# A change to a kernel

A Trainium2 kernel in raw Bass. Each change is traced through the code before it is run; then its result is given, and at the end why.

## The kernel

This version passes the check below. Parts that the changes do not touch are left out, as marked.

~~~python
def gnn_program(nc, x, src, dst, edge_weight, W, W1, b1, gamma, beta, W2, b2, out):
    from contextlib import ExitStack
    import concourse.bass as bass
    from concourse import mybir
    F32, F32R, I32 = mybir.dt.float32, mybir.dt.float32r, mybir.dt.int32
    ALU = mybir.AluOpType
    ACT = mybir.ActivationFunctionType
    P = 128
    N, D = x.shape
    E = src.shape[0]
    HID = W1.shape[1]
    KB = D // P
    MB = HID // P
    EPS = 1e-5
    QUAD = 4
    COLS = -(-E // (P * QUAD)) * QUAD
    GROUPS = COLS // QUAD
    FULL_EDGE_ROWS = E // COLS
    LAST_EDGES = E - FULL_EDGE_ROWS * COLS
    assert FULL_EDGE_ROWS == P - 1
    DUMP_ROWS = P * QUAD
    AHEAD = 4
    ROWS = 4
    CHUNK = P * ROWS
    FULL_CHUNKS = N // CHUNK
    TAIL_NODES = N - FULL_CHUNKS * CHUNK
    TAIL_ROWS = 3
    TAIL_P = TAIL_NODES // TAIL_ROWS
    assert TAIL_P * TAIL_ROWS == TAIL_NODES and TAIL_P <= P and TAIL_P % 16 == 0
    CHUNKS = FULL_CHUNKS + 1
    assert CHUNKS == 2 * GROUPS
    ZERO_PIECES = 40
    ZERO_LEN = N * D // ZERO_PIECES // P
    assert ZERO_PIECES * P * ZERO_LEN == N * D and ZERO_LEN >= DUMP_ROWS * D // P and ZERO_PIECES + AHEAD + 1 <= GROUPS
    COPY_PIECES = 10
    COPY_PARTS = 400
    assert N * D % (COPY_PIECES * COPY_PARTS) == 0
    x1_table = nc.dram_tensor("x1_table", (N + DUMP_ROWS, D), F32, kind="Internal").ap()
    agg_table = nc.dram_tensor("agg_table", (N + DUMP_ROWS, D), F32, kind="Internal").ap()
    def full_chunks(table):
        return table[0:FULL_CHUNKS * CHUNK, :].rearrange("(c p j) d -> c p (j d)", p=P, j=ROWS)
    def tail_chunk(table):
        return table[FULL_CHUNKS * CHUNK:N, :].rearrange("(p j) d -> p (j d)", j=TAIL_ROWS)
    with ExitStack() as ctx:
        def sb(name, shape, dt=F32):
            return ctx.enter_context(nc.sbuf_tensor(name, shape, dt))
        def sem(name):
            return ctx.enter_context(nc.semaphore(name))
# ... lines 49 to 53 left out
        before = sb("before", [P, P])
        gather_ids = [sb(f"gather_ids{i}", [P, COLS], I32) for i in range(2)]
        target_ids = [sb(f"target_ids{i}", [P, COLS], I32) for i in range(2)]
        dump_ids = sb("dump_ids", [P, COLS], I32)
        weights = sb("weights", [P, COLS])
        edge_info = [sb(f"edge_info{i}", [P, GROUPS, 3 * QUAD]) for i in range(2)]
        info_now = [sb(f"info_now{s}", [P, 3 * QUAD]) for s in range(AHEAD)]
        gather_now = [sb(f"gather_now{s}", [P, QUAD], I32) for s in range(AHEAD)]
        scatter_now = [sb(f"scatter_now{s}", [P, QUAD], I32) for s in range(AHEAD)]
        row_norm = [sb(f"row_norm{s}", [P, 2, QUAD]) for s in range(2)]
        row_stats = sb("row_stats", [P, QUAD, 6])
# ... lines 65 to 74 left out
        w_rows = sb("w_rows", [P, KB, D])
        wT_hi = sb("wT_hi", [P, KB, D], F32R)
        wT_lo = sb("wT_lo", [P, KB, D], F32R)
        w1_f = sb("w1_f", [P, KB, HID])
        w1_hi = sb("w1_hi", [P, KB, HID], F32R)
        w1_lo = sb("w1_lo", [P, KB, HID], F32R)
        w2_f = sb("w2_f", [P, MB, D])
        w2_hl = sb("w2_hl", [P, MB, 2, D], F32R)
        b2_bc = sb("b2_bc", [P, D])
        hid_vec = sb("hid_vec", [P, 3, MB])
        b1_v, gamma_v, beta_v = (hid_vec[:, i, :] for i in range(3))
        gram0 = sb("gram0", [P, 2 * D])
        gram_sum = sb("gram_sum", [P, D])
        gram1 = sb("gram1", [P, D + P])
        mu_row = sb("mu_row", [P, D])
        mu_col = sb("mu_col", [P, KB])
        cov = [sb(f"cov{k}", [P, D]) for k in range(KB)]
        w1_cov = w2_f[:, :, :].rearrange("p m d -> p (m d)").rearrange("p (k n) -> p k n", k=KB)
        bn_scale = sb("bn_scale", [P, MB])
        bn_std = sb("bn_std", [P, MB])
        bn_bias = sb("bn_bias", [P, MB])
        bn_mean = sb("bn_mean", [P, MB])
        def carve(arena, start, *shape):
            size = 1
            for n in shape:
                size *= n
            names = "abc"[:len(shape)]
            flat = arena[:, start:start + size]
            tile = flat.rearrange(f"p ({' '.join(names)}) -> p {' '.join(names)}", **dict(zip(names, shape))) if len(shape) > 1 else flat
            return tile, start + size
        def carve_all(arena, *shapes):
            tiles, at = [], 0
            for shape in shapes:
                tile, at = carve(arena, at, *shape)
                tiles.append(tile)
            return tiles
        ARENA = 9728
        ARENA_R = 11264
        arena = sb("arena", [P, ARENA])
        arena_r = sb("arena_r", [P, ARENA_R], F32R)
        LOADS = 4
        x1_in = [sb(f"x1_in{s}", [P, ROWS, D]) for s in range(LOADS)]
        edge_tiles = carve_all(arena, *[(QUAD, D)] * (AHEAD + 4), *[(QUAD * P,)] * 3)
        gathered_rows = edge_tiles[0:AHEAD]
        normed = edge_tiles[AHEAD:AHEAD + 2]
        message = edge_tiles[AHEAD + 2:AHEAD + 4]
        targets_sb = edge_tiles[AHEAD + 4:AHEAD + 6]
        same0, same1, rows_hi0, rows_hi1, rows_lo0, rows_lo1, summed_hi, summed_lo, same_before0, same_before1 = carve_all(
            arena_r, *[(QUAD, QUAD * P)] * 2, *[(QUAD, D)] * 4, *[(KB, QUAD * P)] * 2, *[(QUAD, P)] * 2)
        rows_hi, rows_lo, same_before = [rows_hi0, rows_hi1], [rows_lo0, rows_lo1], [same_before0, same_before1]
        same = [same0, same1]
        same_diagonal = [arena_r[:, s * QUAD * QUAD * P:][:, 0:QUAD * (QUAD + 1) * P].rearrange(
            "p (a x) -> p a x", a=QUAD)[:, :, 0:P] for s in range(2)]
        node_tiles = carve_all(arena, *[(ROWS, D)] * (LOADS + 4), *[(CHUNK,)] * 2)
        agg_in = node_tiles[0:LOADS]
        relu_ln = node_tiles[LOADS:LOADS + 2]
        h = node_tiles[LOADS + 2:LOADS + 4]
        hid = node_tiles[LOADS + 4:LOADS + 6]
        gram_in = carve_all(arena_r, *[(ROWS, 2, D)] * 2)
        node_r = carve_all(arena_r, *[(KB, CHUNK)] * 2, *[(CHUNK,)] * 8)
        hT_hi, hT_lo = node_r[0:2]
        hid_hi, hid_lo = node_r[2:6], node_r[6:10]
        out_sb = [zeros[:, s * ROWS * D:(s + 1) * ROWS * D].rearrange("p (j d) -> p j d", j=ROWS) for s in range(2)]
        ps_a = ctx.enter_context(nc.psum_tensor("ps_a", [P, 4, 512], F32))
        ps_b = ctx.enter_context(nc.psum_tensor("ps_b", [P, 4, 512], F32))
        counts = ps_a[:, 1, 0:QUAD * 2].rearrange("p (b t) -> p b t", t=2)[:, :, 0]
        ids_blank = sem("ids_blank")
        consts_ready = sem("consts_ready")
        ids_loaded = sem("ids_loaded")
        w_loaded = sem("w_loaded")
        w12_loaded = sem("w12_loaded")
        x1_copied = [sem(f"x1_copied{s}") for s in range(2)]
# ... lines 147 to 152 left out
        pool_gate = sem("pool_gate")
        class Layer:
            def __init__(self, n):
# ... lines 156 to 158 left out
                self.gather_ids = gather_ids[1 - n]
                self.info = edge_info[n]
                self.info_ready = sem(f"info_ready_L{n}")
                self.gather_ready = sem(f"gather_ready_L{n}")
                self.gathered = [sem(f"gathered_L{n}_{s}") for s in range(AHEAD)]
                self.moments_ready = sem(f"moments_ready_L{n}")
                self.std_ready = sem(f"std_ready_L{n}")
                self.norm_ready = sem(f"norm_ready_L{n}")
# ... lines 167 to 198 left out
        w12_split = sem("w12_split")
# ... lines 200 to 216 left out
        class Turn:
            def __init__(self, i, per, base):
                self.i, self.per, self.base = i, per, base
            def __add__(self, d):
                return Turn(self.i, self.per, self.base + d)
            @property
            def n(self):
                return self.i * self.per + self.base if self.per else self.base
            def slot(self, slots):
                assert self.per % slots == 0
                return self.base % slots
            def use(self, slots):
                return self.i * (self.per // slots) + self.base // slots if self.per else self.base // slots
            def n_above(self, least):
                return self.per > 0 or self.base > least
            def below(self, end):
                return self.per > 0 or 0 <= self.base < end
        def turns(eng, total, head, tail, step, loop=None):
            for t in range(head):
                step(Turn(0, 0, t))
            passes = (total - head - tail) // AHEAD
            def body(i):
                for u in range(AHEAD):
                    step(Turn(i, AHEAD, head + u))
            if loop:
                loop(passes, body)
            else:
                with eng.Fori(0, passes) as i:
                    body(i)
            for t in range(head + passes * AHEAD, total):
                step(Turn(0, 0, t))
        assert LOADS == 4
        MAIN_PASSES = (CHUNKS - 1 - 3) // LOADS
        def shape_of(n):
            return (TAIL_P, TAIL_ROWS) if isinstance(n, int) and n == CHUNKS - 1 else (P, ROWS)
        def halves(j):
            return range(0, 2), range(2, j)
        def main_schedule(eng, step, loop=None):
            step(0, 0, 0)
            def body(i):
                for u in range(1, LOADS + 1):
                    step(LOADS * i + u, u % LOADS, i + u // LOADS)
# ... lines 259 to 265 left out
        def chunk_schedule(eng, step, single=2):
# ... lines 267 to 271 left out
        def chunk_of(table, c):
            if isinstance(c, int) and c == CHUNKS - 1:
                return tail_chunk(table)
            return full_chunks(table)[bass.ds(c, 1), :, :].rearrange("c p e -> p (c e)")
        def tile_of(tile, c):
            p, j = shape_of(c)
            return tile[0:p, 0:j, :].rearrange("p j d -> p (j d)")
        @block.sync
        def _(sp):
            sp.sem_inc(out_retired, 2)
            def pieces(table):
                return table[0:N, :].rearrange("n d -> (n d)").rearrange("(i a e) -> i a e", i=COPY_PIECES, a=COPY_PARTS)
            def copy_piece(i):
                if i >= 2:
                    sp.wait_ge(x1_copied[i % 2], 16 * (i // 2))
                sp.dma_start(pieces(x1_table)[i], pieces(x)[i]).then_inc(x1_copied[i % 2], 16)
            copy_piece(0)
            sp.wait_ge(ids_blank, 1)
            def load_edges(tile, ids):
                sp.dma_start(tile[0:FULL_EDGE_ROWS, :],
                             ids[0:FULL_EDGE_ROWS * COLS].rearrange("(p c) -> p c", c=COLS)).then_inc(ids_loaded, 16)
                sp.dma_start(tile[FULL_EDGE_ROWS:P, 0:LAST_EDGES],
                             ids[FULL_EDGE_ROWS * COLS:E].rearrange("(p c) -> p c", p=1)).then_inc(ids_loaded, 16)
            for i, ids in ((1, dst), (0, src)):
                load_edges(gather_ids[i], ids)
                load_edges(target_ids[i], ids)
            load_edges(weights, edge_weight)
            sp.dma_start(w_rows[:, :, :], W.rearrange("(b p) i -> p b i", p=P)).then_inc(w_loaded, 16)
            sp.wait_ge(consts_ready, 1)
            for table in (x1_table, agg_table):
                sp.dma_start(table[N:N + DUMP_ROWS, :].rearrange("(p j) d -> p (j d)", p=P),
                             zeros[:, 0:QUAD * D]).then_inc(dump_zeroed, 16)
            for i in range(1, COPY_PIECES):
                copy_piece(i)
            agg_pieces = agg_table[0:N, :].rearrange("n d -> (n d)").rearrange("(i p e) -> i p e", i=ZERO_PIECES, p=P)
            def zero_piece(i):
                sp.wait_ge(layers[0].normed_ready, i + AHEAD + 2)
                sp.dma_start(agg_pieces[bass.ds(i, 1), :, :].rearrange("i p e -> p (i e)"), zeros[:, :]).then_inc(agg_zeroed, 16)
            def load_w1():
                sp.dma_start(w1_f[:, :, :], W1.rearrange("(k p) n -> p k n", p=P)).then_inc(w12_loaded, 16)
            def load_w2():
                sp.dma_start(w2_f[:, :, :], W2.rearrange("(m p) n -> p m n", p=P)).then_inc(w12_loaded, 16)
            def load_vectors():
                sp.dma_start(b2_bc[:, :], b2.rearrange("(a n) -> a n", a=1).to_broadcast([P, D])).then_inc(w12_loaded, 16)
                with nc.allow_non_contiguous_dma(reason="three vectors of HID values, once"):
                    for i, v in enumerate((b1, gamma, beta)):
                        sp.dma_start(hid_vec[:, i, :], v.rearrange("(m p) -> p m", p=P)).then_inc(w12_loaded, 16)
            BETWEEN = ZERO_PIECES // 4
            for part, load in enumerate((load_w1, load_w2, load_vectors, None)):
                with sp.Fori(part * BETWEEN, (part + 1) * BETWEEN) as i:
                    zero_piece(i)
                if load:
                    load()
            sp.wait_ge(layers[0].retired, GROUPS + AHEAD)
            def load_stats(c, s, k):
                sp.wait_ge(stats_taken, c + 1)
                sp.dma_start(tile_of(x1_in[s], c), chunk_of(x1_table, c)).then_inc(stats_loaded[s], 16)
            chunk_schedule(sp, load_stats)
            sp.wait_ge(stats_taken, CHUNKS + 2)
            def load_gram_x(t):
                s = t.slot(LOADS)
                sp.dma_start(tile_of(x1_in[s], t.n), chunk_of(x1_table, t.n)).then_inc(gram_x_loaded[s], 16)
            def load_gram_agg(t):
                s = t.slot(LOADS)
                sp.dma_start(tile_of(agg_in[s], t.n), chunk_of(agg_table, t.n)).then_inc(gram_a_loaded[s], 16)
            def load_gram(t):
                if t.n_above(LOADS - 1):
                    sp.wait_ge(gram_h, t.n + 1)
                    load_gram_x(t)
                load_gram_agg(t)
# ... lines 342 to 346 left out
            def load_main(n, s):
                sp.dma_start(tile_of(x1_in[s], n), chunk_of(x1_table, n)).then_inc(main_loaded[s], 16)
                sp.dma_start(tile_of(agg_in[s], n), chunk_of(agg_table, n)).then_inc(main_loaded[s], 16)
# ... lines 350 to 359 left out
            STORE_PASSES = (CHUNKS - LOADS - 1) // LOADS
# ... lines 361 to 365 left out
        @block.gpsimd
        def _(pool):
            dump_pattern = [[0, GROUPS], [1, QUAD]]
            for t in (dump_ids, target_ids[0], target_ids[1]):
                pool.iota(t[:, :], pattern=dump_pattern, base=N, channel_multiplier=QUAD)
            pool.memset(gather_ids[0][:, :], 0)
            pool.memset(gather_ids[1][:, :], 0)
            pool.memset(weights[:, :], 0.0).then_inc(ids_blank, 1)
            pool.memset(zeros[:, :], 0.0).then_inc(consts_ready, 1)
            pool.memset(node_moments[:, :, :, :], 1.0)
            pool.memset(eps_col[:, :], EPS)
            pool.memset(ident[:, :], 0.0)
            pool.memset(ones[:, :], 1.0).then_inc(consts_ready, 1)
            pool.wait_ge(consts_ready, 2)
            pool.affine_select(out=ident[:, :], in_=ident[:, :], compare_op=ALU.not_equal, fill=1.0,
                               base=0, pattern=[[-1, P]], channel_multiplier=1)
            pool.affine_select(out=before[:, :], in_=ones[:, :], compare_op=ALU.is_gt, fill=0.0,
                               base=0, pattern=[[1, P]], channel_multiplier=-1).then_inc(consts_ready, 1)
            for l in layers:
                pool.sem_inc(l.retired, AHEAD)
            def gather(l, t):
                s = t.slot(AHEAD)
                for a in range(QUAD):
                    pool.indirect_dma_start(gathered_rows[s][:, a, :], None, l.gather_from,
                                            bass.IndirectOffsetOnAxis(ap=gather_now[s][:, a:a + 1], axis=0)
                                            ).then_inc(l.gathered[s], 16)
            def scatter(l, t):
                for a in range(QUAD):
                    pool.indirect_dma_start(l.scatter_to,
                                            bass.IndirectOffsetOnAxis(ap=scatter_now[t.slot(AHEAD)][:, a:a + 1], axis=0),
                                            message[t.slot(2)][:, a, :], None, compute_op=ALU.add
                                            ).then_inc(l.scattered[t.slot(2)], 16)
            def gather_next(l, t):
                pool.wait_ge(l.gather_ready, t.n + 1)
                pool.wait_ge(l.normed_ready, t.n - AHEAD + 1)
                pool.sem_inc(pool_gate, 1)
                gather(l, t)
            def step(l, t):
                pool.wait_ge(l.scatter_ready, t.n + 3)
                pool.wait_ge(l.message_ready, t.n + 3)
                pool.sem_inc(pool_gate, 1)
                scatter(l, t)
                if (t + (AHEAD + 1)).below(GROUPS):
                    gather_next(l, t + (AHEAD + 1))
                pool.wait_ge(l.scattered[t.slot(2)], (t.use(2) + 1) * (16 * QUAD))
                pool.sem_inc(l.retired, 1)
            for l in layers:
                for g in range(AHEAD):
                    pool.wait_ge(l.gather_ready, g + 1)
                    gather(l, Turn(0, 0, g))
                gather_next(l, Turn(0, 0, AHEAD))
                if l.n == 0:
                    for s in range(2):
                        pool.wait_ge(x1_copied[s], 16 * COPY_PIECES // 2)
                    pool.wait_ge(dump_zeroed, 32)
                else:
                    pool.wait_ge(agg_zeroed, 16 * ZERO_PIECES)
                turns(pool, GROUPS, 2, AHEAD + 1, lambda t: step(l, t))
        @block.scalar
        def _(act):
            act.wait_ge(wT_done, 1)
            act.activation(wT_hi[:, :, :].rearrange("p k o -> p (k o)"), ps_a[:, 0, 0:KB * D], ACT.Copy).then_inc(wT_ready, 1)
            for l in layers:
                act.sem_inc(l.message_ready, 2)
# ... lines 430 to 436 left out
            def std(l, t):
                s = t.slot(2)
                act.wait_ge(l.moments_ready, t.n + 1)
                act.activation(row_std[s][:, :], row_moments[s][:, :, 1], ACT.Sqrt, bias=eps_col[:, :]).then_inc(l.std_ready, 1)
            def norm(l, t):
# ... lines 442 to 445 left out
                if l.n == 1:
                    act.wait_ge(l.message_done, t.n + 1)
                for a in range(QUAD):
                    ins = act.activation(normed[s][:, a, :], gathered_rows[t.slot(AHEAD)][:, a, :], ACT.Relu,
                                         scale=row_norm[s][:, 0, a:a + 1], bias=row_norm[s][:, 1, a:a + 1])
                ins.then_inc(l.normed_ready, 1)
            def weigh(l, t):
                s = t.slot(2)
                act.wait_ge(l.normed_ready, t.n + 1)
                for a in range(QUAD):
                    act.activation(rows_hi[s][:, a, :], normed[s][:, a, :], ACT.Copy,
                                   scale=info_now[t.slot(AHEAD)][:, QUAD + a:QUAD + a + 1]).then_inc(l.rows_hi_ready, 1)
# ... lines 458 to 467 left out
            def edges(l, t):
                if (t + 1).below(GROUPS):
                    take_targets(l, t + 1)
                if (t + -1).below(GROUPS):
                    take_message(l, t + -1)
                if (t + 2).below(GROUPS):
                    std(l, t + 2)
                if l.n == 0 and t.below(GROUPS):
                    take_sums(l, t)
                if l.n == 0 and (t + 1).below(GROUPS):
                    weigh(l, t + 1)
                if (t + 2).below(GROUPS):
                    norm(l, t + 2)
            for l in layers:
                edges(l, Turn(0, 0, -2))
                edges(l, Turn(0, 0, -1))
                turns(act, GROUPS + 1, 1, 3, lambda t: edges(l, t))
            act.wait_ge(stats_done, CHUNKS)
            act.activation(node_std[:, :, :], node_moments[:, :, :, 1], ACT.Sqrt, bias=eps_col[:, :]).then_inc(node_std_ready, 1)
            def relu_norm(c, s, load):
                p, j = shape_of(c)
                for r in range(j):
                    ins = act.activation(relu_ln[s][0:p, r, :], x1_in[load][0:p, r, :], ACT.Relu,
                                         scale=norm_now[s][0:p, 0, r:r + 1], bias=norm_now[s][0:p, 1, r:r + 1])
                return ins
# ... lines 493 to 542 left out
        def _(dve):
            class Chain:
                def __init__(self):
                    self.before, self.n = 0, 0
                def then(self, ins):
                    self.n += 1
                    ins.then_inc(dve_step, 1)
                    return self.n
                def wait(self, number=None):
                    dve.wait_ge(dve_step, self.before + (self.n if number is None else number))
            chain = Chain()
            def looped(count, per, body):
                start = chain.before + chain.n
                with dve.Fori(0, count) as i:
                    chain.before, chain.n = i * per + start, 0
                    body(i)
                    assert chain.n == per, chain.n
                chain.before, chain.n = start + count * per, 0
            dve.wait_ge(ids_loaded, 16 * 10)
            for n in range(2):
                view = lambda t: t[:, :].rearrange("p (g a) -> p g a", a=QUAD)
                chain.then(dve.tensor_copy(edge_info[n][:, :, 0:QUAD], view(target_ids[n])))
                chain.then(dve.tensor_copy(edge_info[n][:, :, QUAD:2 * QUAD], view(weights)))
                chain.then(dve.tensor_copy(edge_info[n][:, :, 2 * QUAD:3 * QUAD], view(dump_ids)))
                chain.wait()
                dve.tensor_tensor(edge_info[n][:, :, 2 * QUAD:3 * QUAD], edge_info[n][:, :, 2 * QUAD:3 * QUAD],
                                  edge_info[n][:, :, 0:QUAD], ALU.subtract).then_inc(info_built, 1)
            dve.wait_ge(info_built, 2)
            def pick_gather(l, t):
                dve.tensor_copy(gather_now[t.slot(AHEAD)][:, :],
                                l.gather_ids[:, bass.ds(t.n * QUAD, QUAD)]).then_inc(l.gather_ready, 1)
            def pick_info(l, t):
                if t.n_above(1):
                    dve.wait_ge(l.scatter_ready, t.n + -1)
                dve.tensor_copy(info_now[t.slot(AHEAD)][:, :],
                                l.info[:, bass.ds(t.n, 1), :].rearrange("p g i -> p (g i)")).then_inc(l.info_ready, 1)
            def row_statistics(l, t):
                dve.wait_ge(l.gathered[t.slot(AHEAD)], (t.use(AHEAD) + 1) * (16 * QUAD))
                for a in range(QUAD):
                    ins = dve.bn_stats(row_stats[:, a, :], gathered_rows[t.slot(AHEAD)][:, a, :])
                return chain.then(ins)
            def row_aggregates(l, t, number):
                chain.wait(number)
                if (t + AHEAD).below(GROUPS):
                    pick_gather(l, t + AHEAD)
                for a in range(QUAD):
                    ins = dve.bn_aggr(row_moments[t.slot(2)][:, a, :], row_stats[:, a, :])
                ins.then_inc(l.moments_ready, 1)
# ... lines 591 to 648 left out
            def keep_aggregates(c, s, number):
                p, j = shape_of(c)
                chain.wait(number)
                dve.tensor_copy(node_moments[0:p, bass.ds(c, 1), 0:j, :].rearrange("p c j t -> p (c j t)"),
                                chunk_moments[s][0:p, 0:j, :].rearrange("p j t -> p (j t)")).then_inc(stats_done, 1)
            def edge_step(l, t):
                here, next1, next2 = (u.below(GROUPS) for u in (t, t + 1, t + 2))
                sums, nodes = here and l.n == 0, here and l.n == 1
                if (t + 3).below(GROUPS):
                    pick_info(l, t + 3)
                if next2:
                    rows = row_statistics(l, t + 2)
                if nodes:
                    nodes0 = node_statistics(t.n * 2, 0, t.n)
                if next1 and l.n == 0:
                    compare(l, t + 1)
                if next2:
                    row_aggregates(l, t + 2, rows)
                if next1 and l.n == 1:
                    compare(l, t + 1)
                if nodes:
                    nodes0 = node_aggregates(t.n * 2, 0, nodes0)
                if next1:
                    compare_before(l, t + 1)
                if nodes:
                    nodes1 = node_statistics(t.n * 2 + 1, 1, t.n)
                if sums:
                    sums_low(l, t, 0)
                if next2:
                    rstd = row_rstd(l, t + 2)
                if nodes:
                    keep_aggregates(t.n * 2, 0, nodes0)
                if sums:
                    sums_low(l, t, 1)
                if here:
                    moved = dump_shift(l, t)
                if nodes:
                    nodes1 = node_aggregates(t.n * 2 + 1, 1, nodes1)
                if next2:
                    row_shift(l, t + 2, rstd)
                if here:
                    scatter_rows(l, t, moved)
                if l.n == 0 and next1:
                    weigh_low(l, t + 1)
                if nodes:
                    keep_aggregates(t.n * 2 + 1, 1, nodes1)
# ... lines 695 to 703 left out
            dve.tensor_tensor(wT_lo[:, :, :].rearrange("p k o -> p (k o)"), ps_a[:, 0, 0:KB * D],
                              wT_hi[:, :, :].rearrange("p k o -> p (k o)").bitcast(F32), ALU.subtract).then_inc(wT_ready, 1)
            EDGE = 3
            NODE = 4
            for l in layers:
                for g in range(AHEAD):
                    pick_gather(l, Turn(0, 0, g))
                if l.n == 1:
                    dve.wait_ge(layers[0].scatter_ready, GROUPS + 2)
                pick_info(l, Turn(0, 0, 0))
                if l.n == 1:
                    dve.wait_ge(w12_loaded, 16 * 6)
                    chain.then(dve.tensor_copy(w1_hi[:, :, :], w1_f[:, :, :]))
                    chain.then(dve.tensor_copy(w2_hl[:, :, 0, :], w2_f[:, :, :]))
                    chain.wait()
                    dve.tensor_tensor(w1_lo[:, :, :], w1_f[:, :, :], w1_hi[:, :, :].bitcast(F32), ALU.subtract)
                    dve.tensor_tensor(w2_hl[:, :, 1, :], w2_f[:, :, :], w2_hl[:, :, 0, :].bitcast(F32),
                                      ALU.subtract).then_inc(w12_split, 1)
                    dve.wait_ge(layers[0].retired, GROUPS + AHEAD)
                edge_step(l, Turn(0, 0, -2))
                edge_step(l, Turn(0, 0, -1))
                turns(dve, GROUPS, 1, AHEAD + 2, lambda t: edge_step(l, t),
                      loop=lambda passes, body: looped(passes, AHEAD * (EDGE + NODE * l.n), body))
            dve.wait_ge(node_std_ready, 1)
            chain.then(dve.reciprocal(node_rstd[:, :, :], node_std[:, :, :]))
            chain.wait()
            chain.then(dve.scalar_tensor_tensor(node_shift[:, :, :], node_moments[:, :, :, 0], -1.0, node_rstd[:, :, :],
                                                ALU.mult, ALU.mult))
            chain.wait()
            def pick_norm(c, s):
                dve.tensor_copy(norm_now[s][:, 0, :], node_rstd[:, bass.ds(c, 1), :].rearrange("p c j -> p (c j)"))
                dve.tensor_copy(norm_now[s][:, 1, :], node_shift[:, bass.ds(c, 1), :].rearrange("p c j -> p (c j)")).then_inc(norm_picked, 1)
# ... lines 736 to 904 left out
            def edges(l, t):
                if l.n == 0:
                    sum_rows(l, t)
                else:
                    count(l, t)
                    sum_messages(l, t)
                if (t + 2).below(GROUPS):
                    spread(l, t + 2)
                if l.n == 0:
                    count(l, t)
                    multiply(l, t)
# ... lines 916 to 1010 left out
def kernel(x, src, dst, edge_weight, L0_gnn_W, L1_gnn_W1, L1_gnn_b1, L1_gnn_gamma, L1_gnn_beta, L1_gnn_W2, L1_gnn_b2):
# ... lines 1012 to 1019 left out
    aps = {name: nc.dram_tensor(f"in_{name}", arrays[f"in_{name}"].shape,
                                mybir.dt.from_np(arrays[f"in_{name}"].dtype), kind="ExternalInput").ap()
           for name in given}
    out = nc.dram_tensor("out", arrays["in_x"].shape, mybir.dt.float32, kind="ExternalOutput").ap()
# ... lines 1024 to 1027 left out
~~~

## The check

Each version is built for the chip and then run in the instruction-level simulator with its race detector on. The run must end, and the outputs must be finite and agree with the reference within bounds. A version can fail by a data race, a semaphore race, a deadlock, NaN or inf, wrong values, a read of memory that it has not written, or a refusal by the build. The simulator fills memory that was never written with NaN and refuses most reads of bytes that still belong to an earlier tile. The race detector takes semaphore waits and drains, with what follows from them, as order. Queue order serves between TensorE's matmuls and transposes, except in the row-tile case below; on another engine it does not order a compute instruction's write after an earlier compute instruction's read, whatever the distance. It also counts as data races, when nothing orders them, two engines on one PSUM bank and 32-partition quadrant, reads included; two matmuls from different row tiles of one tiling mode into one bank and quadrant; and two Pool instructions in which different Q7 cores both read or both write the same 16 partitions, the cores being counted from each operand's start partition. A wait on an engine's compute instruction covers its earlier compute instructions. Most reads of SBUF or PSUM bytes last written under another tensor's name are refused, padding included.

## Change 1, to the kernel above

~~~diff
--- before.py
+++ after.py
@@ -18,8 +18,13 @@
     FULL_EDGE_ROWS = E // COLS
     LAST_EDGES = E - FULL_EDGE_ROWS * COLS
     assert FULL_EDGE_ROWS == P - 1
+    EVEN_ROWS = FULL_EDGE_ROWS // 16 * 16
+    LOAD_PARTS = 16 * 3
     DUMP_ROWS = P * QUAD
     AHEAD = 4
+    RING = (20, 8)
+    LEAD = (22, 8)
+    SPREAD = GROUPS - 4
     ROWS = 4
     CHUNK = P * ROWS
     FULL_CHUNKS = N // CHUNK
@@ -58,7 +63,6 @@
         weights = sb("weights", [P, COLS])
         edge_info = [sb(f"edge_info{i}", [P, GROUPS, 3 * QUAD]) for i in range(2)]
         info_now = [sb(f"info_now{s}", [P, 3 * QUAD]) for s in range(AHEAD)]
-        gather_now = [sb(f"gather_now{s}", [P, QUAD], I32) for s in range(AHEAD)]
         scatter_now = [sb(f"scatter_now{s}", [P, QUAD], I32) for s in range(AHEAD)]
         row_norm = [sb(f"row_norm{s}", [P, 2, QUAD]) for s in range(2)]
         row_stats = sb("row_stats", [P, QUAD, 6])
@@ -75,21 +79,10 @@
         w_rows = sb("w_rows", [P, KB, D])
         wT_hi = sb("wT_hi", [P, KB, D], F32R)
         wT_lo = sb("wT_lo", [P, KB, D], F32R)
-        w1_f = sb("w1_f", [P, KB, HID])
-        w1_hi = sb("w1_hi", [P, KB, HID], F32R)
-        w1_lo = sb("w1_lo", [P, KB, HID], F32R)
-        w2_f = sb("w2_f", [P, MB, D])
-        w2_hl = sb("w2_hl", [P, MB, 2, D], F32R)
         b2_bc = sb("b2_bc", [P, D])
         hid_vec = sb("hid_vec", [P, 3, MB])
         b1_v, gamma_v, beta_v = (hid_vec[:, i, :] for i in range(3))
-        gram0 = sb("gram0", [P, 2 * D])
-        gram_sum = sb("gram_sum", [P, D])
-        gram1 = sb("gram1", [P, D + P])
-        mu_row = sb("mu_row", [P, D])
         mu_col = sb("mu_col", [P, KB])
-        cov = [sb(f"cov{k}", [P, D]) for k in range(KB)]
-        w1_cov = w2_f[:, :, :].rearrange("p m d -> p (m d)").rearrange("p (k n) -> p k n", k=KB)
         bn_scale = sb("bn_scale", [P, MB])
         bn_std = sb("bn_std", [P, MB])
         bn_bias = sb("bn_bias", [P, MB])
@@ -98,49 +91,65 @@
             size = 1
             for n in shape:
                 size *= n
-            names = "abc"[:len(shape)]
+            names = "abcd"[:len(shape)]
             flat = arena[:, start:start + size]
             tile = flat.rearrange(f"p ({' '.join(names)}) -> p {' '.join(names)}", **dict(zip(names, shape))) if len(shape) > 1 else flat
             return tile, start + size
-        def carve_all(arena, *shapes):
-            tiles, at = [], 0
-            for shape in shapes:
-                tile, at = carve(arena, at, *shape)
-                tiles.append(tile)
-            return tiles
-        ARENA = 9728
-        ARENA_R = 11264
-        arena = sb("arena", [P, ARENA])
-        arena_r = sb("arena_r", [P, ARENA_R], F32R)
+        SLOT = QUAD * D
+        SLOTS = RING[0] + 5
+        arena = sb("arena", [P, SLOTS * SLOT])
+        WEIGHTS_R = 2 * KB * HID + 2 * MB * D
+        arena_r = sb("arena_r", [P, 2 * WEIGHTS_R], F32R)
         LOADS = 4
-        x1_in = [sb(f"x1_in{s}", [P, ROWS, D]) for s in range(LOADS)]
-        edge_tiles = carve_all(arena, *[(QUAD, D)] * (AHEAD + 4), *[(QUAD * P,)] * 3)
-        gathered_rows = edge_tiles[0:AHEAD]
-        normed = edge_tiles[AHEAD:AHEAD + 2]
-        message = edge_tiles[AHEAD + 2:AHEAD + 4]
-        targets_sb = edge_tiles[AHEAD + 4:AHEAD + 6]
-        same0, same1, rows_hi0, rows_hi1, rows_lo0, rows_lo1, summed_hi, summed_lo, same_before0, same_before1 = carve_all(
-            arena_r, *[(QUAD, QUAD * P)] * 2, *[(QUAD, D)] * 4, *[(KB, QUAD * P)] * 2, *[(QUAD, P)] * 2)
-        rows_hi, rows_lo, same_before = [rows_hi0, rows_hi1], [rows_lo0, rows_lo1], [same_before0, same_before1]
-        same = [same0, same1]
-        same_diagonal = [arena_r[:, s * QUAD * QUAD * P:][:, 0:QUAD * (QUAD + 1) * P].rearrange(
+        ring = [carve(arena, s * SLOT, QUAD, D)[0] for s in range(RING[0])]
+        EDGE_AT = RING[0] * SLOT
+        normed = [carve(arena, EDGE_AT + s * SLOT, QUAD, D)[0] for s in range(2)]
+        message = [carve(arena, EDGE_AT + (2 + s) * SLOT, QUAD, D)[0] for s in range(2)]
+        targets_sb = [carve(arena, EDGE_AT + 4 * SLOT + s * QUAD * P, QUAD * P)[0] for s in range(2)]
+        work_r = WEIGHTS_R
+        same = [carve(arena_r, work_r + s * QUAD * QUAD * P, QUAD, QUAD * P)[0] for s in range(2)]
+        same_diagonal = [arena_r[:, work_r + s * QUAD * QUAD * P:][:, 0:QUAD * (QUAD + 1) * P].rearrange(
             "p (a x) -> p a x", a=QUAD)[:, :, 0:P] for s in range(2)]
-        node_tiles = carve_all(arena, *[(ROWS, D)] * (LOADS + 4), *[(CHUNK,)] * 2)
-        agg_in = node_tiles[0:LOADS]
-        relu_ln = node_tiles[LOADS:LOADS + 2]
-        h = node_tiles[LOADS + 2:LOADS + 4]
-        hid = node_tiles[LOADS + 4:LOADS + 6]
-        gram_in = carve_all(arena_r, *[(ROWS, 2, D)] * 2)
-        node_r = carve_all(arena_r, *[(KB, CHUNK)] * 2, *[(CHUNK,)] * 8)
-        hT_hi, hT_lo = node_r[0:2]
-        hid_hi, hid_lo = node_r[2:6], node_r[6:10]
+        before_at = work_r + 2 * QUAD * QUAD * P
+        same_before = [carve(arena_r, before_at + s * QUAD * P, QUAD, P)[0] for s in range(2)]
+        sums_at = before_at + 2 * QUAD * P
+        summed_hi, summed_lo = (carve(arena_r, sums_at + s * KB * QUAD * P, KB, QUAD * P)[0] for s in range(2))
+        assert sums_at + 2 * KB * QUAD * P + SLOT <= 2 * WEIGHTS_R and 3 * SLOT <= WEIGHTS_R
+        rows_hi = [carve(arena_r, at, QUAD, D)[0] for at in (sums_at + 2 * KB * QUAD * P, 0)]
+        rows_lo = [carve(arena_r, at, QUAD, D)[0] for at in (SLOT, 2 * SLOT)]
+        assert RING[1] <= 8 and RING[0] >= 19 and ROWS * D == SLOT
+        agg_in = [carve(arena, s * SLOT, ROWS, D)[0] for s in range(LOADS)]
+        relu_ln = [carve(arena, (4 + s) * SLOT, ROWS, D)[0] for s in range(2)]
+        h = [carve(arena, (6 + s) * SLOT, ROWS, D)[0] for s in range(2)]
+        x1_in = [carve(arena, (8 + s) * SLOT, ROWS, D)[0] for s in range(LOADS)]
+        w1_f = carve(arena, 12 * SLOT, KB, HID)[0]
+        w2_f = carve(arena, 14 * SLOT, MB, D)[0]
+        w1_cov = carve(arena, 14 * SLOT, KB, HID)[0]
+        hid = [carve(arena, 16 * SLOT + s * CHUNK, CHUNK)[0] for s in range(2)]
+        gram0, bn_at = carve(arena, 17 * SLOT, 2 * D)
+        gram1, bn_at = carve(arena, bn_at, D + P)
+        gram_sum, bn_at = carve(arena, bn_at, D)
+        mu_row, bn_at = carve(arena, bn_at, D)
+        cov = [carve(arena, bn_at + k * D, D)[0] for k in range(KB)]
+        assert bn_at + KB * D <= RING[0] * SLOT
+        w1_hi = carve(arena_r, 0, KB, HID)[0]
+        w1_lo = carve(arena_r, KB * HID, KB, HID)[0]
+        w2_hl = carve(arena_r, 2 * KB * HID, MB, 2, D)[0]
+        gram_in = [carve(arena_r, work_r + s * ROWS * 2 * D, ROWS, 2, D)[0] for s in range(2)]
+        node_r = [carve(arena_r, work_r + s * KB * CHUNK, KB, CHUNK)[0] for s in range(2)]
+        hid_at = work_r + 2 * KB * CHUNK
+        hT_hi, hT_lo = node_r
+        hid_hi = [carve(arena_r, hid_at + m * CHUNK, CHUNK)[0] for m in range(4)]
+        hid_lo = [carve(arena_r, hid_at + (4 + m) * CHUNK, CHUNK)[0] for m in range(4)]
         out_sb = [zeros[:, s * ROWS * D:(s + 1) * ROWS * D].rearrange("p (j d) -> p j d", j=ROWS) for s in range(2)]
         ps_a = ctx.enter_context(nc.psum_tensor("ps_a", [P, 4, 512], F32))
         ps_b = ctx.enter_context(nc.psum_tensor("ps_b", [P, 4, 512], F32))
         counts = ps_a[:, 1, 0:QUAD * 2].rearrange("p (b t) -> p b t", t=2)[:, :, 0]
         ids_blank = sem("ids_blank")
         consts_ready = sem("consts_ready")
-        ids_loaded = sem("ids_loaded")
+        dst_loaded = sem("dst_loaded")
+        src_loaded = sem("src_loaded")
+        info_loaded = sem("info_loaded")
         w_loaded = sem("w_loaded")
         w12_loaded = sem("w12_loaded")
         x1_copied = [sem(f"x1_copied{s}") for s in range(2)]
@@ -159,8 +168,9 @@
                 self.gather_ids = gather_ids[1 - n]
                 self.info = edge_info[n]
                 self.info_ready = sem(f"info_ready_L{n}")
-                self.gather_ready = sem(f"gather_ready_L{n}")
-                self.gathered = [sem(f"gathered_L{n}_{s}") for s in range(AHEAD)]
+                self.ring = RING[n]
+                self.lead = LEAD[n]
+                self.gathered = [sem(f"gathered_L{n}_{s}") for s in range(RING[n])]
                 self.moments_ready = sem(f"moments_ready_L{n}")
                 self.std_ready = sem(f"std_ready_L{n}")
                 self.norm_ready = sem(f"norm_ready_L{n}")
@@ -231,19 +241,19 @@
                 return self.per > 0 or self.base > least
             def below(self, end):
                 return self.per > 0 or 0 <= self.base < end
-        def turns(eng, total, head, tail, step, loop=None):
+        def turns(eng, total, head, tail, step, loop=None, per=AHEAD):
             for t in range(head):
                 step(Turn(0, 0, t))
-            passes = (total - head - tail) // AHEAD
+            passes = (total - head - tail) // per
             def body(i):
-                for u in range(AHEAD):
-                    step(Turn(i, AHEAD, head + u))
+                for u in range(per):
+                    step(Turn(i, per, head + u))
             if loop:
                 loop(passes, body)
             else:
                 with eng.Fori(0, passes) as i:
                     body(i)
-            for t in range(head + passes * AHEAD, total):
+            for t in range(head + passes * per, total):
                 step(Turn(0, 0, t))
         assert LOADS == 4
         MAIN_PASSES = (CHUNKS - 1 - 3) // LOADS
@@ -286,22 +296,12 @@
                     sp.wait_ge(x1_copied[i % 2], 16 * (i // 2))
                 sp.dma_start(pieces(x1_table)[i], pieces(x)[i]).then_inc(x1_copied[i % 2], 16)
             copy_piece(0)
-            sp.wait_ge(ids_blank, 1)
-            def load_edges(tile, ids):
-                sp.dma_start(tile[0:FULL_EDGE_ROWS, :],
-                             ids[0:FULL_EDGE_ROWS * COLS].rearrange("(p c) -> p c", c=COLS)).then_inc(ids_loaded, 16)
-                sp.dma_start(tile[FULL_EDGE_ROWS:P, 0:LAST_EDGES],
-                             ids[FULL_EDGE_ROWS * COLS:E].rearrange("(p c) -> p c", p=1)).then_inc(ids_loaded, 16)
-            for i, ids in ((1, dst), (0, src)):
-                load_edges(gather_ids[i], ids)
-                load_edges(target_ids[i], ids)
-            load_edges(weights, edge_weight)
-            sp.dma_start(w_rows[:, :, :], W.rearrange("(b p) i -> p b i", p=P)).then_inc(w_loaded, 16)
+            copy_piece(1)
             sp.wait_ge(consts_ready, 1)
             for table in (x1_table, agg_table):
                 sp.dma_start(table[N:N + DUMP_ROWS, :].rearrange("(p j) d -> p (j d)", p=P),
                              zeros[:, 0:QUAD * D]).then_inc(dump_zeroed, 16)
-            for i in range(1, COPY_PIECES):
+            for i in range(2, COPY_PIECES):
                 copy_piece(i)
             agg_pieces = agg_table[0:N, :].rearrange("n d -> (n d)").rearrange("(i p e) -> i p e", i=ZERO_PIECES, p=P)
             def zero_piece(i):
@@ -316,13 +316,12 @@
                 with nc.allow_non_contiguous_dma(reason="three vectors of HID values, once"):
                     for i, v in enumerate((b1, gamma, beta)):
                         sp.dma_start(hid_vec[:, i, :], v.rearrange("(m p) -> p m", p=P)).then_inc(w12_loaded, 16)
-            BETWEEN = ZERO_PIECES // 4
-            for part, load in enumerate((load_w1, load_w2, load_vectors, None)):
-                with sp.Fori(part * BETWEEN, (part + 1) * BETWEEN) as i:
-                    zero_piece(i)
-                if load:
-                    load()
+            with sp.Fori(0, ZERO_PIECES) as i:
+                zero_piece(i)
+            load_vectors()
             sp.wait_ge(layers[0].retired, GROUPS + AHEAD)
+            load_w1()
+            load_w2()
             def load_stats(c, s, k):
                 sp.wait_ge(stats_taken, c + 1)
                 sp.dma_start(tile_of(x1_in[s], c), chunk_of(x1_table, c)).then_inc(stats_loaded[s], 16)
@@ -366,11 +365,12 @@
         @block.gpsimd
         def _(pool):
             dump_pattern = [[0, GROUPS], [1, QUAD]]
-            for t in (dump_ids, target_ids[0], target_ids[1]):
+            pool.memset(gather_ids[1][:, :], 0).then_inc(ids_blank, 1)
+            for t in (dump_ids, target_ids[0]):
                 pool.iota(t[:, :], pattern=dump_pattern, base=N, channel_multiplier=QUAD)
-            pool.memset(gather_ids[0][:, :], 0)
-            pool.memset(gather_ids[1][:, :], 0)
             pool.memset(weights[:, :], 0.0).then_inc(ids_blank, 1)
+            pool.iota(target_ids[1][:, :], pattern=dump_pattern, base=N, channel_multiplier=QUAD)
+            pool.memset(gather_ids[0][:, :], 0).then_inc(ids_blank, 1)
             pool.memset(zeros[:, :], 0.0).then_inc(consts_ready, 1)
             pool.memset(node_moments[:, :, :, :], 1.0)
             pool.memset(eps_col[:, :], EPS)
@@ -383,46 +383,60 @@
                                base=0, pattern=[[1, P]], channel_multiplier=-1).then_inc(consts_ready, 1)
             for l in layers:
                 pool.sem_inc(l.retired, AHEAD)
-            def gather(l, t):
-                s = t.slot(AHEAD)
-                for a in range(QUAD):
-                    pool.indirect_dma_start(gathered_rows[s][:, a, :], None, l.gather_from,
-                                            bass.IndirectOffsetOnAxis(ap=gather_now[s][:, a:a + 1], axis=0)
-                                            ).then_inc(l.gathered[s], 16)
+            def gather(l, op):
+                g, a = op // QUAD, op % QUAD
+                if a == 0 and g >= l.ring:
+                    pool.wait_ge(l.normed_ready, g - l.ring + 1)
+                    pool.sem_inc(pool_gate, 1)
+                pool.indirect_dma_start(ring[g % l.ring][:, a, :], None, l.gather_from,
+                                        bass.IndirectOffsetOnAxis(ap=l.gather_ids[:, op:op + 1], axis=0)
+                                        ).then_inc(l.gathered[g % l.ring], 16)
             def scatter(l, t):
+                pool.wait_ge(l.scatter_ready, t + 3)
+                pool.wait_ge(l.message_ready, t + 3)
+                pool.sem_inc(pool_gate, 1)
                 for a in range(QUAD):
                     pool.indirect_dma_start(l.scatter_to,
-                                            bass.IndirectOffsetOnAxis(ap=scatter_now[t.slot(AHEAD)][:, a:a + 1], axis=0),
-                                            message[t.slot(2)][:, a, :], None, compute_op=ALU.add
-                                            ).then_inc(l.scattered[t.slot(2)], 16)
-            def gather_next(l, t):
-                pool.wait_ge(l.gather_ready, t.n + 1)
-                pool.wait_ge(l.normed_ready, t.n - AHEAD + 1)
-                pool.sem_inc(pool_gate, 1)
-                gather(l, t)
-            def step(l, t):
-                pool.wait_ge(l.scatter_ready, t.n + 3)
-                pool.wait_ge(l.message_ready, t.n + 3)
-                pool.sem_inc(pool_gate, 1)
-                scatter(l, t)
-                if (t + (AHEAD + 1)).below(GROUPS):
-                    gather_next(l, t + (AHEAD + 1))
-                pool.wait_ge(l.scattered[t.slot(2)], (t.use(2) + 1) * (16 * QUAD))
-                pool.sem_inc(l.retired, 1)
+                                            bass.IndirectOffsetOnAxis(ap=scatter_now[t % AHEAD][:, a:a + 1], axis=0),
+                                            message[t % 2][:, a, :], None, compute_op=ALU.add
+                                            ).then_inc(l.scattered[t % 2], 16)
+            def gathers_before(l, t):
+                return QUAD * l.lead + min(t, SPREAD) * QUAD * (GROUPS - l.lead) // SPREAD
+            pool.wait_ge(ids_blank, 3)
+            pool.wait_ge(dst_loaded, LOAD_PARTS)
             for l in layers:
-                for g in range(AHEAD):
-                    pool.wait_ge(l.gather_ready, g + 1)
-                    gather(l, Turn(0, 0, g))
-                gather_next(l, Turn(0, 0, AHEAD))
+                if l.n == 1:
+                    pool.wait_ge(src_loaded, LOAD_PARTS)
+                for op in range(QUAD * l.lead):
+                    gather(l, op)
                 if l.n == 0:
                     for s in range(2):
                         pool.wait_ge(x1_copied[s], 16 * COPY_PIECES // 2)
                     pool.wait_ge(dump_zeroed, 32)
                 else:
                     pool.wait_ge(agg_zeroed, 16 * ZERO_PIECES)
-                turns(pool, GROUPS, 2, AHEAD + 1, lambda t: step(l, t))
+                for t in range(GROUPS):
+                    scatter(l, t)
+                    if t < GROUPS - 1:
+                        for op in range(gathers_before(l, t), gathers_before(l, t + 1)):
+                            gather(l, op)
+                    pool.wait_ge(l.scattered[t % 2], (t // 2 + 1) * (16 * QUAD))
+                    pool.sem_inc(l.retired, 1)
         @block.scalar
         def _(act):
+            def load_edges(tile, ids, loaded):
+                for p0, p1, cols in ((0, EVEN_ROWS, COLS), (EVEN_ROWS, FULL_EDGE_ROWS, COLS), (FULL_EDGE_ROWS, P, LAST_EDGES)):
+                    act.dma_start(tile[p0:p1, 0:cols], ids[p0 * COLS:p0 * COLS + (p1 - p0) * cols].rearrange(
+                        "(p c) -> p c", c=cols)).then_inc(loaded, 16)
+            act.wait_ge(ids_blank, 1)
+            load_edges(gather_ids[1], dst, dst_loaded)
+            act.wait_ge(ids_blank, 2)
+            load_edges(target_ids[0], src, info_loaded)
+            load_edges(weights, edge_weight, info_loaded)
+            act.dma_start(w_rows[:, :, :], W.rearrange("(b p) i -> p b i", p=P)).then_inc(w_loaded, 16)
+            act.wait_ge(ids_blank, 3)
+            load_edges(target_ids[1], dst, info_loaded)
+            load_edges(gather_ids[0], src, src_loaded)
             act.wait_ge(wT_done, 1)
             act.activation(wT_hi[:, :, :].rearrange("p k o -> p (k o)"), ps_a[:, 0, 0:KB * D], ACT.Copy).then_inc(wT_ready, 1)
             for l in layers:
@@ -446,7 +460,7 @@
                 if l.n == 1:
                     act.wait_ge(l.message_done, t.n + 1)
                 for a in range(QUAD):
-                    ins = act.activation(normed[s][:, a, :], gathered_rows[t.slot(AHEAD)][:, a, :], ACT.Relu,
+                    ins = act.activation(normed[s][:, a, :], ring[t.slot(l.ring)][:, a, :], ACT.Relu,
                                          scale=row_norm[s][:, 0, a:a + 1], bias=row_norm[s][:, 1, a:a + 1])
                 ins.then_inc(l.normed_ready, 1)
             def weigh(l, t):
@@ -481,7 +495,7 @@
             for l in layers:
                 edges(l, Turn(0, 0, -2))
                 edges(l, Turn(0, 0, -1))
-                turns(act, GROUPS + 1, 1, 3, lambda t: edges(l, t))
+                turns(act, GROUPS + 1, 1, 3, lambda t: edges(l, t), per=l.ring)
             act.wait_ge(stats_done, CHUNKS)
             act.activation(node_std[:, :, :], node_moments[:, :, :, 1], ACT.Sqrt, bias=eps_col[:, :]).then_inc(node_std_ready, 1)
             def relu_norm(c, s, load):
@@ -558,7 +572,8 @@
                     body(i)
                     assert chain.n == per, chain.n
                 chain.before, chain.n = start + count * per, 0
-            dve.wait_ge(ids_loaded, 16 * 10)
+            dve.wait_ge(ids_blank, 3)
+            dve.wait_ge(info_loaded, 3 * LOAD_PARTS)
             for n in range(2):
                 view = lambda t: t[:, :].rearrange("p (g a) -> p g a", a=QUAD)
                 chain.then(dve.tensor_copy(edge_info[n][:, :, 0:QUAD], view(target_ids[n])))
@@ -568,23 +583,20 @@
                 dve.tensor_tensor(edge_info[n][:, :, 2 * QUAD:3 * QUAD], edge_info[n][:, :, 2 * QUAD:3 * QUAD],
                                   edge_info[n][:, :, 0:QUAD], ALU.subtract).then_inc(info_built, 1)
             dve.wait_ge(info_built, 2)
-            def pick_gather(l, t):
-                dve.tensor_copy(gather_now[t.slot(AHEAD)][:, :],
-                                l.gather_ids[:, bass.ds(t.n * QUAD, QUAD)]).then_inc(l.gather_ready, 1)
             def pick_info(l, t):
                 if t.n_above(1):
                     dve.wait_ge(l.scatter_ready, t.n + -1)
                 dve.tensor_copy(info_now[t.slot(AHEAD)][:, :],
                                 l.info[:, bass.ds(t.n, 1), :].rearrange("p g i -> p (g i)")).then_inc(l.info_ready, 1)
             def row_statistics(l, t):
-                dve.wait_ge(l.gathered[t.slot(AHEAD)], (t.use(AHEAD) + 1) * (16 * QUAD))
+                dve.wait_ge(l.gathered[t.slot(l.ring)], (t.use(l.ring) + 1) * (16 * QUAD))
                 for a in range(QUAD):
-                    ins = dve.bn_stats(row_stats[:, a, :], gathered_rows[t.slot(AHEAD)][:, a, :])
+                    ins = dve.bn_stats(row_stats[:, a, :], ring[t.slot(l.ring)][:, a, :])
                 return chain.then(ins)
             def row_aggregates(l, t, number):
                 chain.wait(number)
-                if (t + AHEAD).below(GROUPS):
-                    pick_gather(l, t + AHEAD)
+                if (t + 1).below(GROUPS):
+                    pick_info(l, t + 1)
                 for a in range(QUAD):
                     ins = dve.bn_aggr(row_moments[t.slot(2)][:, a, :], row_stats[:, a, :])
                 ins.then_inc(l.moments_ready, 1)
@@ -654,8 +666,6 @@
             def edge_step(l, t):
                 here, next1, next2 = (u.below(GROUPS) for u in (t, t + 1, t + 2))
                 sums, nodes = here and l.n == 0, here and l.n == 1
-                if (t + 3).below(GROUPS):
-                    pick_info(l, t + 3)
                 if next2:
                     rows = row_statistics(l, t + 2)
                 if nodes:
@@ -706,24 +716,32 @@
             EDGE = 3
             NODE = 4
             for l in layers:
-                for g in range(AHEAD):
-                    pick_gather(l, Turn(0, 0, g))
                 if l.n == 1:
                     dve.wait_ge(layers[0].scatter_ready, GROUPS + 2)
                 pick_info(l, Turn(0, 0, 0))
                 if l.n == 1:
-                    dve.wait_ge(w12_loaded, 16 * 6)
-                    chain.then(dve.tensor_copy(w1_hi[:, :, :], w1_f[:, :, :]))
-                    chain.then(dve.tensor_copy(w2_hl[:, :, 0, :], w2_f[:, :, :]))
-                    chain.wait()
-                    dve.tensor_tensor(w1_lo[:, :, :], w1_f[:, :, :], w1_hi[:, :, :].bitcast(F32), ALU.subtract)
-                    dve.tensor_tensor(w2_hl[:, :, 1, :], w2_f[:, :, :], w2_hl[:, :, 0, :].bitcast(F32),
-                                      ALU.subtract).then_inc(w12_split, 1)
                     dve.wait_ge(layers[0].retired, GROUPS + AHEAD)
                 edge_step(l, Turn(0, 0, -2))
                 edge_step(l, Turn(0, 0, -1))
-                turns(dve, GROUPS, 1, AHEAD + 2, lambda t: edge_step(l, t),
-                      loop=lambda passes, body: looped(passes, AHEAD * (EDGE + NODE * l.n), body))
+                SPLIT_AT = 8
+                first = (1, SPLIT_AT)[l.n]
+                for t in range(first):
+                    edge_step(l, Turn(0, 0, t))
+                if l.n == 1:
+                    dve.wait_ge(w12_loaded, 16 * 6)
+                    chain.then(dve.tensor_copy(w1_hi, w1_f))
+                    chain.then(dve.tensor_copy(w2_hl[:, :, 0, :], w2_f))
+                    chain.wait()
+                    dve.tensor_tensor(w1_lo, w1_f, w1_hi.bitcast(F32), ALU.subtract)
+                    dve.tensor_tensor(w2_hl[:, :, 1, :], w2_f, w2_hl[:, :, 0, :].bitcast(F32),
+                                      ALU.subtract).then_inc(w12_split, 1)
+                passes = (GROUPS - first - (AHEAD + 2)) // l.ring
+                def edge_pass(i):
+                    for u in range(l.ring):
+                        edge_step(l, Turn(i, l.ring, first + u))
+                looped(passes, l.ring * (EDGE + NODE * l.n), edge_pass)
+                for t in range(first + passes * l.ring, GROUPS):
+                    edge_step(l, Turn(0, 0, t))
             dve.wait_ge(node_std_ready, 1)
             chain.then(dve.reciprocal(node_rstd[:, :, :], node_std[:, :, :]))
             chain.wait()
~~~

### Trace

1. The hunks in order.
   - Constants: RING, LEAD, SPREAD, EVEN_ROWS and LOAD_PARTS are new.
   - `gather_now` goes. The weights, gram, `x1_in` and `cov` tiles move into `arena` or `arena_r`, both re-carved.
   - `ids_loaded` splits into `dst_loaded`, `src_loaded` and `info_loaded`. `gather_ready` goes, and `gathered` has one semaphore per ring slot.
   - `turns` gains `per`.
   - SP loses the edge and W loads. Its w1/w2 loads move behind layer 0.
   - Pool reorders its memsets. Gathers read `l.gather_ids` directly and are spread over unrolled steps.
   - ACT issues the edge loads, and `norm` reads `ring`.
   - DVE: new waits, `pick_info` moves into `row_aggregates`, the w1/w2 split moves after 8 steps of layer 1, and the loops run per ring.

2. Sizes. The old edge carve of 32D + 1536 = 9728 gives D=256, KB=2, SLOT=1024. The asserts fit N=50000, CHUNKS=98, GROUPS=49, COLS=196; those numbers serve below. Is `sums_at + 2*KB*QUAD*P + SLOT <= 2*WEIGHTS_R` satisfied? HID is not printed. `w1_f` at slots 12-13 and `w2_f` at 14-15 match HID=1024, MB=8, 2048 words each. Then WEIGHTS_R=8192, `same` is 8192..12287, `same_before` ..13311, sums ..15359, `rows_hi[0]` ..16383, and 16384 is the arena. The assert holds with equality. HID=512 would break it, but two-slot spacing and `range(4)` hid tiles instead of MB speak against that.

3. Space. Removed: 38912 + 45056 + 16384 + 32768 + 16384 + 7680 + 64 = 157248 bytes. Added: 102400 + 65536 = 167936. Growth is 10688. Estimated other tensors (zeros 10000, ids 4704, edge_info 4704, node arrays about 7840, W tiles 6144, small ones about 3200) come to about 36.6 KB. The total is near 204.5 KB of about 212,800 bytes. The undeclared small tensors in lines 49-53 and 65-74 are partly estimated; the exact total cannot be formed.

4. Overlaps in `arena`. Ring of layer 0 is slots 0-19; edge work is 20-24. Layer 1's ring is 0-7, `x1_in` 8-11, w1_f 12-13, w2_f 14-15, hid 16, gram tiles from 17 to 17*1024+1920, below 20*1024. Are `load_w1`, `load_w2` and `load_stats` ordered after layer 0's ring readers? They follow `sp.wait_ge(layers[0].retired, GROUPS + AHEAD)`. A retired group went through its `norm` on ACT, PE, message and scatter, so both readers (bn_stats through moments, and norm) precede. Closed.

5. Overlaps in `arena_r`. `w1_hi` at 0 covers `rows_hi[1]`, `rows_lo[0]`, `rows_lo[1]`. These are written only for `l.n == 0`. DVE writes w1_hi after its own `wait_ge(layers[0].retired, ...)`, so the PE reads are ordered. `same_diagonal` for s=1 takes 10240..12799, but its last used column is 1920+127, inside `same[1]`. No foreign tensor name is involved.

6. Node phase aliases. `agg_in` takes slots 0-3, as the old one took the gathered tiles; its loading gate lies partly in unseen lines 342-346 and is unchanged. `relu_ln` takes slots 4-5, last read by ACT for groups 44 and 45. Does ACT overwrite them unordered? Its `take_message` for those groups depends on PE results made from their `normed`, and `wait_ge(stats_done, CHUNKS)` follows. `h` at 6-7 comes after DVE's `node_std_ready` wait, which covers ACT's earlier norms.

7. Loads. `ids_blank` 1 covers gather_ids[1]; 2 covers dump_ids, target_ids[0] and weights, since a wait covers earlier Pool instructions; 3 covers the rest. Each `load_edges` issues three DMAs: rows 0-111, 112-126, and row 127 with LAST_EDGES columns, so 48. `dst_loaded` 48 and `src_loaded` 48 are full totals, and `info_loaded` 3*48 = 144 is all nine. No partial count is used; the Trainium skill's DMA page warns of such counts where DMAs in flight share one semaphore. W's load on ACT is plain HWDGE.

8. Gather slot reuse. Group g>=ring waits `normed_ready >= g - ring + 1`, that is, group g-ring normed. Its bn_stats preceded via `moments_ready`. The `gathered[g % ring]` counter cannot rise for a new use before DVE passed the old wait, and DVE waits 64*(use+1), the sum of four DMAs. All 196 columns: `gathers_before(0)`=88, (45)=88+108=196 in layer 0; 32+164=196 in layer 1. Nothing is missed or repeated.

9. Deadlock in layer 0? LEAD 22 exceeds ring 20: groups 20 and 21 wait for `normed_ready` 1 and 2 before any scatter. Norms 0 and 1 happen in ACT's `edges(-2)` and `edges(-1)`, before any message. At t=0, ops 88-89 are group 22 and wait for 3; norm(2) is in `edges(0)`, before `take_message(0)` in `edges(1)`, on which scatter(0) already waited. At t=2, ops to 94 reach group 23, wait 4, available 5. Need grows 0.6 per step, supply 1.

10. Layer 1 starvation? Before scatter t the groups fully issued are (32+3.64t)/4. Needed is t+3, with margin t+4. t=43: 188/4=47 against 46, or 47 with margin. t=44: 192/4=48, need 47. t=45: 49. The slot waits: group 48 wants `normed_ready` 41 near t=44, where 47 are available. No cycle.

11. Loops. ACT layer 0: (50-1-3)//20=2 passes, turns 1..40, tail 41..49; layer 1: 46//8=5 passes. DVE layer 0: (49-1-6)//20=2; layer 1: (49-8-6)//8=4, turns 8..39, then 40..48. 20 and 8 divide by 2 and 4, so `slot` asserts hold. Base 22 with ring 20 gives slot 2, use i+1: correct. In-loop `t+3` stays at most 43. The chain count per turn is unchanged, since neither pick used the chain.

12. `pick_info` move. `row_aggregates(l, t+2)` picks t+3, same groups as before, from group 1 at step -2. Its overwrite of slot (t-1)%4 now also follows `chain.wait(rows)`, hence is no weaker. The removed `gather_ready` wait is replaced by the static id table plus load waits.

13. Split move. PE's wait on `w12_split` is in unseen lines; a wait at the start of layer 1 would deadlock with DVE's first eight steps, but nothing printed shows one. `w12_loaded` 96 has all six DMAs, issued by SP with no dependence on DVE's later steps. `.bitcast` applies to the carved F32R access pattern as before.

14. Weighing. No printed line gives a failure. The riskiest new access is the gather into reused ring slots, closed by `pool.wait_ge(l.normed_ready, g - l.ring + 1)`. Residual risks are the unseen place of the `w12_split` wait and the space total. The forecast is a pass.

Verdict before the run: it passes the check (chance of passing: 77 in 100).

### Result

The version passed the check. It also gave the right result on a Trainium2 chip.

## Why change 1 passed

A near version deadlocked:

~~~text
DeadlockException: Deadlock detected!
simulate(): machine quiescent with 16 timeline(s) still parked — deadlock:
  core 0 I-10170: parked on SemWait { wait: SyncWait { sync_type: semaphore, id: 151, ant_name: Some("sums_lo_ready_L0"), wait_mode: sem_ge_reg, wait_value: None, wait_reg: Some("PE_tmp_10167") }, receive_overhead_ns: 12 }
  core 0 I-1718: parked on SemWait { wait: SyncWait { sync_type: semaphore, id: 148, ant_name: Some("scatter_ready_L0"), wait_mode: sem_ge_imm, wait_value: Some(47), wait_reg: None }, receive_overhead_ns: 8 }
[cut]
~~~

From that version to this one:

~~~diff
--- before.py
+++ after.py
@@ -25,4 +25,5 @@
     RING = (20, 8)
     LEAD = (22, 8)
+    SPREAD = GROUPS - 4
     ROWS = 4
     CHUNK = P * ROWS
@@ -401,5 +402,5 @@
                                             ).then_inc(l.scattered[t % 2], 16)
             def gathers_before(l, t):
-                return QUAD * l.lead + t * QUAD * (GROUPS - l.lead) // (GROUPS - 1)
+                return QUAD * l.lead + min(t, SPREAD) * QUAD * (GROUPS - l.lead) // SPREAD
             pool.wait_ge(ids_blank, 3)
             pool.wait_ge(dst_loaded, LOAD_PARTS)
@@ -595,4 +596,6 @@
             def row_aggregates(l, t, number):
                 chain.wait(number)
+                if (t + 1).below(GROUPS):
+                    pick_info(l, t + 1)
                 for a in range(QUAD):
                     ins = dve.bn_aggr(row_moments[t.slot(2)][:, a, :], row_stats[:, a, :])
@@ -664,6 +667,4 @@
                 here, next1, next2 = (u.below(GROUPS) for u in (t, t + 1, t + 2))
                 sums, nodes = here and l.n == 0, here and l.n == 1
-                if (t + 3).below(GROUPS):
-                    pick_info(l, t + 3)
                 if next2:
                     rows = row_statistics(l, t + 2)
~~~

The easiest place to break is the pacing of gathers against scatters. Pool issues both in order. Before `scatter(l, t)` gets its `scatter_ready`, DVE's `edge_step` runs `row_statistics(l, t + 2)`, which waits for every gather of group t+2. So, as long as there is a group t+2, 4(t+3) gathers must be issued before scatter t.

Take 49 groups, the count the trace derived. The near version spread layer 0's gathers over `(GROUPS - 1)` = 48 steps. Before scatter 43 it had issued 88 + 96 = 184, just the 184 needed. Before scatter 44 it had 88 + 99 = 187 of 188. One gather of group 46 stood behind a scatter that waits for `t + 3` = 47. That is the parked wait on `scatter_ready_L0`, value 47. The wait on `sums_lo_ready_L0` fits too, since `sums_low` follows `row_statistics` on DVE.

`SPREAD = GROUPS - 4` gives 88 + 105 = 193 at t=44 and all 196 at t=45. Layer 1 then has 192 of 188 at t=44 and 196 of 192 at t=45. Reused slots are held by `pool.wait_ge(l.normed_ready, g - l.ring + 1)`, whose demand never exceeds what is normed.

The deciding rule comes from the code: in-order waits form a cycle. The moved `pick_info` was not run separately; nothing in the message points to it.

The trace in hindsight. The forecast was right. Step 10 decided it: it counts issued groups against t+3 at t=43, 44 and 45, but only for layer 1. For layer 0, where the near version stopped, step 9 counts slot waits and never the gathers DVE needs. Step 14 names slot reuse as the riskiest access, not this pacing.

Step 5 is false in "`w1_hi` at 0 covers `rows_hi[1]`, `rows_lo[0]`, `rows_lo[1]`": with its HID of 1024, `w1_hi` is words 0 to 2047, while `rows_lo[1]` is 2048 to 3071, under `w1_lo`.

HID in step 2 was inferred, step 3 estimated unseen tensors, and step 13 rested on the unseen `w12_split` wait. The pass settles that the build fits and that wait does not deadlock.

To carry over. When prefetches are interleaved by a formula with in-order steps that wait on consumers of those prefetches, compare the count issued before each step with the count its wait needs, for every layer and up to the last steps, since one missing gather is enough to deadlock.
